# Gated masked cross-attention, then a routed squared-ReLU expert feed-forward with residuals

A Trainium2 kernel in raw Bass, and a series of changes to it. Each change is traced through the code, then its result is given.

A context loop over `NB` multiplies the context by `w_k` and `w_v` on the tensor engine, the scalar and vector engines split the results in `ps` into high and low float32r parts, and the sync engine stores them in DRAM. The main part then walks blocks of four 128-token tiles: the expert matmuls of block `B` are interleaved with normalisation, attention and routing for the tiles of block `B + 1`. Each float32 product is formed from three float32r matmuls, with expert weights split on the Pool engine into rings of three slots. PSUM banks 0 to 1 hold the expert sums, 2 to 4 the hidden rows and 5 to 7 the attention work. Counting semaphores order all engines, and several are given a starting count so that the first waits on free buffers are met.

## The inputs

The reference program's inputs, by name, type and shape:

~~~text
x: float32 [4, 1024, 256]
ctx_768: float32 [4, 154, 192]
mask_BxS2_bk0: bool [4, 154]
g_xattn: float32 [1]
g_ffn: float32 [1]
L0_xattn_W_q: float32 [256, 512]
L0_xattn_W_k: float32 [192, 512]
L0_xattn_W_v: float32 [192, 512]
L0_xattn_W_o: float32 [512, 256]
L0_xattn_b_o: float32 [256]
L0_ffn_gate_w: float32 [32, 256]
L0_ffn_e_bias: float32 [32]
L0_ffn_up_w: float32 [32, 128, 256]
L0_ffn_down_w: float32 [32, 256, 128]
L0_ffn_shared_up_w: float32 [512, 256]
L0_ffn_shared_down_w: float32 [256, 512]
~~~

## The kernel

This version passes the check below.

~~~python
from contextlib import ExitStack
import concourse.bass as bass
from concourse import mybir
F32 = mybir.dt.float32
F32R = mybir.dt.float32r
BF16 = mybir.dt.bfloat16
I32 = mybir.dt.int32
U32 = mybir.dt.uint32
U8 = mybir.dt.uint8
ALU = mybir.AluOpType
ACT = mybir.ActivationFunctionType
AX_X = mybir.AxisListType.X
P = 128
EPS = 1e-5
BIG = 3.0e38
RSQRT_MAGIC = 1597463007.0
ROUTED_SCALE = 2.5
def flamingo_block(nc, x, ctx_t, mask, g_xattn, g_ffn, w_q, w_k, w_v, w_o, b_o, gate_t, e_bias,
                   w_moe, eye, iota, out):
    n_tok, D = x.shape
    NB, CD, J = ctx_t.shape
    INNER = w_q.shape[1]
    DH = 64
    NH = INNER // DH
    SCALE = float(DH) ** -0.5
    KC = D // P
    MC = INNER // P
    NE = e_bias.shape[0]
    NG, GE, TOPG, TOPK = 8, NE // 8, 4, 6
    NX = w_moe.shape[1]
    EW = KC * P
    BT = 512
    TB = BT // P
    N_BLK = n_tok // BT
    XT = NX // TB
    BLK_B = n_tok // NB // BT
    BANK_H = (3, 3, 2)
    HJ = NH * J
    NCH = -(-HJ // P)
    AV = [(m, c) for m in range(MC) for c in range(NCH)
          if c * P < (2 * m + 2) * J and (c + 1) * P > 2 * m * J]
    NAV = len(AV)
    WIN = P + J + P
    RING = 3
    assert XT % RING == 0 and NX == TB * XT
    x_tiles = x.rearrange("(t p) d -> t p d", p=P)
    out_blk = out.rearrange("(b t p) d -> b p t d", p=P, t=TB)
    comb_dram = nc.dram_tensor("combine_weights", [NX, n_tok], F32, kind="Internal").ap()
    kd_hi = nc.dram_tensor("keys_hi", [NB, P, NH * J], F32, kind="Internal").ap()
    kd_lo = nc.dram_tensor("keys_lo", [NB, P, NH * J], F32, kind="Internal").ap()
    vd_hi = nc.dram_tensor("values_hi", [NB, P, NAV * P], F32, kind="Internal").ap()
    vd_lo = nc.dram_tensor("values_lo", [NB, P, NAV * P], F32, kind="Internal").ap()
    with ExitStack() as ctx:
        def sb(name, shape, dt):
            return ctx.enter_context(nc.sbuf_tensor(name, shape, dt))
        def sem(name):
            return ctx.enter_context(nc.semaphore(name))
        ps = ctx.enter_context(nc.psum_tensor("ps", [P, 8, 512], F32))
        acc = ps[:, 0:2, :]
        hid = ps[:, 2:5, :]
        att = ps[:, 5:8, :]
        w_raw = sb("w_raw", [P, NX, 2 * EW], F32)
        wu_hi = sb("wu_hi", [P, RING, EW], F32R)
        wu_lo = sb("wu_lo", [P, RING, EW], F32R)
        wd_hi = sb("wd_hi", [P, RING, EW], F32R)
        wd_lo = sb("wd_lo", [P, RING, EW], F32R)
        wq_hi = sb("wq_hi", [P, KC * INNER], F32R)
        wq_lo = sb("wq_lo", [P, KC * INNER], F32R)
        wo_hi = sb("wo_hi", [P, MC * D], F32R)
        wo_lo = sb("wo_lo", [P, MC * D], F32R)
        gate_hi = sb("gate_hi", [P, KC, P], F32R)
        gate_lo = sb("gate_lo", [P, KC, P], F32R)
        k_hi = sb("k_hi", [P, NH, J], F32R)
        k_lo = sb("k_lo", [P, NH, J], F32R)
        v_hi = sb("v_hi", [P, NAV * P], F32R)
        v_lo = sb("v_lo", [P, NAV * P], F32R)
        ident = sb("ident", [P, P], F32)
        iota_f = sb("iota_f", [P, NE], F32)
        bias_e = sb("bias_e", [P, NE], F32)
        bias_o = sb("bias_o", [P, D], F32)
        gates = sb("gates", [P, 2], F32)
        tanh_g = sb("tanh_g", [P, 2], F32)
        mask_u8 = sb("mask_u8", [P, NB, J], U8)
        mask_add = sb("mask_add", [P, NB, J], BF16)
        row0 = sb("row0", [P, P], BF16)
        ones = sb("ones", [P, EW], F32)
        ones_row = sb("ones_row", [NX - NE, 512], F32)
        gate_raw = sb("gate_raw", [P, KC, NE], F32)
        x_in = sb("x_in", [P, D], F32)
        x_n = sb("x_n", [P, D], F32)
        x1t_hi = sb("x1t_hi", [P, EW], F32R)
        x1t_lo = sb("x1t_lo", [P, EW], F32R)
        q_hi = sb("q_hi", [P, INNER], F32R)
        q_lo = sb("q_lo", [P, INNER], F32R)
        prob = sb("prob", [P, NCH * P], F32)
        pt_hi = sb("pt_hi", [P, NCH * P], F32R)
        pt_lo = sb("pt_lo", [P, NCH * P], F32R)
        at_hi, at_lo = q_hi, q_lo
        nmax = sb("nmax", [P, NH], F32)
        psum_exp = sb("psum_exp", [P, NH], F32)
        rsum = sb("rsum", [P, NH], F32)
        ln_s = sb("ln_s", [P, 16], F32)
        ln_i = sb("ln_i", [P, 2], I32)
        x1 = sb("x1", [P, 2, TB, D], F32)
        x2t_hi = sb("x2t_hi", [P, 2, KC, BT], F32R)
        x2t_lo = sb("x2t_lo", [P, 2, KC, BT], F32R)
        lt_sb = sb("lt_sb", [P, P], F32)
        exp_l = sb("exp_l", [P, NE], F32)
        score = sb("score", [P, NE], F32)
        biased = sb("biased", [P, NE], F32)
        grp = sb("grp", [P, 96], F32)
        grp_i = sb("grp_i", [P, 16], U32)
        hot_g = sb("hot_g", [P, TOPG, NG], F32)
        masked = sb("masked", [P, NE], F32)
        hot = sb("hot", [P, TOPK, NE], F32)
        sel = sb("sel", [P, NE], F32)
        weighted = sb("weighted", [P, NE], F32)
        comb = sb("comb", [P, P], F32)
        comb_t = sb("comb_t", [NE, P], F32)
        comb_b = sb("comb_b", [P, RING, BT], F32)
        act_f = sb("act_f", [P, RING, BT], F32)
        act_hi = sb("act_hi", [P, RING, BT], F32R)
        act_lo = sb("act_lo", [P, RING, BT], F32R)
        y_t = act_f[:, 0:KC, :]
        raw_a = act_f[:, :, :].rearrange("p a b -> p (a b)")
        raw_b = comb_b[:, :, :].rearrange("p a b -> p (a b)")
        raw_c = x1[:, :, :, :].rearrange("p a t d -> p (a t d)")
        ctx_raw = prob[:, 0:NB * 2 * J].rearrange("p (b c j) -> p b c j", b=NB, c=2)
        wk_hi = act_hi[:, :, :].rearrange("p a b -> p (a b)")[:, 0:2 * INNER]
        wk_lo = act_lo[:, :, :].rearrange("p a b -> p (a b)")[:, 0:2 * INNER]
        wv_hi = x2t_hi[:, 1, :, :].rearrange("p a b -> p (a b)")
        wv_lo = x2t_lo[:, 1, :, :].rearrange("p a b -> p (a b)")
        win_hi = x2t_hi[:, 0, :, :].rearrange("p a b -> p (a b)")[:, 0:2 * WIN].rearrange("p (c w) -> p c w", c=2)
        win_lo = x2t_lo[:, 0, :, :].rearrange("p a b -> p (a b)")[:, 0:2 * WIN].rearrange("p (c w) -> p c w", c=2)
        s_zero = sem("rows_cleared")
        s_const = sem("constants_loaded")
        s_wa = sem("attention_weights_loaded")
        s_wm = sem("expert_weights_loaded")
        s_ones = sem("ones_ready")
        s_mask = sem("mask_ready")
        s_tanh = sem("tanh_ready")
        s_split = sem("attention_weights_split")
        s_win = sem("context_split")
        s_kvp = sem("keys_values_in_psum")
        s_kvh = sem("keys_values_hi")
        s_kvl = sem("keys_values_lo")
        s_kvs = sem("keys_values_stored")
        s_x = sem("x_loaded")
        s_kv = sem("keys_values_loaded")
        s_xn = sem("normed")
        s_xt = sem("normed_t_psum")
        s_xth = sem("normed_t_hi")
        s_xtl = sem("normed_t_lo")
        s_q = sem("q_psum")
        s_qh = sem("q_hi_ready")
        s_ql = sem("q_lo_ready")
        s_s = sem("scores_psum")
        s_nm = sem("max_ready")
        s_p = sem("exp_ready")
        s_pn = sem("prob_ready")
        s_pt = sem("prob_t_psum")
        s_pth = sem("prob_t_hi")
        s_ptl = sem("prob_t_lo")
        s_a = sem("heads_psum")
        s_ah = sem("heads_hi")
        s_al = sem("heads_lo")
        s_o = sem("attn_out_psum")
        s_x1 = sem("residual_ready")
        s_lt = sem("logits_t_psum")
        s_lts = sem("logits_t_sbuf")
        s_l = sem("logits_psum")
        s_e = sem("logits_exp")
        s_c = sem("combine_ready")
        s_ct = sem("combine_t_psum")
        s_cts = sem("combine_t_sbuf")
        s_cd = sem("combine_stored")
        s_wu = sem("up_staged")
        s_wd = sem("down_staged")
        s_cb = [sem(f"combine_row_{i}") for i in range(RING)]
        s_up = sem("hidden_psum")
        s_sq = sem("squared")
        s_g = sem("weighted_hidden")
        s_gh = sem("hidden_hi")
        s_gl = sem("hidden_lo")
        s_dn = sem("down_done")
        s_y = sem("sum_t_sbuf")
        s_yt = sem("sum_psum")
        s_out = sem("output_ready")
        s_st = sem("output_stored")
        s_x1free = sem("residual_free")
        block = ctx.enter_context(nc.Block())
        def three(o, l_hi, l_lo, r_hi, r_lo, start, stop):
            nc.tensor.matmul(o, l_hi, r_lo, start=start, stop=False, skip_group_check=True)
            nc.tensor.matmul(o, l_lo, r_hi, start=False, stop=False, skip_group_check=True)
            return nc.tensor.matmul(o, l_hi, r_hi, start=False, stop=stop, skip_group_check=True)
        @block.sync
        def _(sp):
            sp.sem_inc(s_x1free, 1)
            for dst, src in ((ident[:], eye), (iota_f[:], iota),
                             (bias_e[:], e_bias.partition_broadcast(P)),
                             (bias_o[:], b_o.partition_broadcast(P)),
                             (gates[:, 0:1], g_xattn.partition_broadcast(P)),
                             (gates[:, 1:2], g_ffn.partition_broadcast(P)),
                             (gate_raw[:], gate_t.rearrange("(c p) e -> p c e", p=P))):
                sp.dma_start(dst, src).then_inc(s_const, 16)
            sp.wait_ge(s_zero, 1)
            sp.dma_start(mask_u8[0:1, :, :], mask.rearrange("(a b) j -> a b j", a=1)).then_inc(s_const, 16)
            half = CD - P
            for dst, src in (
                (raw_a[:, 0:INNER], w_k[0:P, :]), (raw_a[0:half, INNER:2 * INNER], w_k[P:CD, :]),
                (raw_b[:, 0:INNER], w_v[0:P, :]), (raw_b[0:half, INNER:2 * INNER], w_v[P:CD, :]),
                (ctx_raw[:, :, 0, :], ctx_t[:, 0:P, :].rearrange("b p j -> p b j")),
                (ctx_raw[0:half, :, 1, :], ctx_t[:, P:CD, :].rearrange("b p j -> p b j")),
                (raw_c[:, 0:KC * INNER].rearrange("p (c n) -> p c n", c=KC), w_q.rearrange("(c p) n -> p c n", p=P)),
            ):
                sp.dma_start(dst, src).then_inc(s_wa, 16)
            sp.wait_ge(s_split, 1)
            sp.dma_start(raw_a[:, 0:MC * D].rearrange("p (c n) -> p c n", c=MC),
                         w_o.rearrange("(c p) n -> p c n", p=P)).then_inc(s_wa, 16)
            sp.wait_ge(s_ones, 1)
            sp.dma_start(comb_dram[NE:NX, :].rearrange("e (a n) -> e a n", n=512),
                         ones_row[:, :].unsqueeze(1).broadcast_to([NX - NE, n_tok // 512, 512])).then_inc(s_cd, 16)
            with sp.Fori(0, NB) as b:
                sp.wait_ge(s_kvl, 6 * b + 12)
                for dst, src in ((kd_hi, k_hi[:, :, :].rearrange("p a b -> p (a b)")),
                                 (kd_lo, k_lo[:, :, :].rearrange("p a b -> p (a b)")),
                                 (vd_hi, v_hi[:]), (vd_lo, v_lo[:])):
                    sp.dma_start(dst[b], src.bitcast(F32)).then_inc(s_kvs, 16)
            sp.wait_ge(s_kvs, 64 * NB)
            for e0 in range(0, NX, 12):
                sp.dma_start(w_raw[:, e0:e0 + 12, :], w_moe[:, e0:e0 + 12, :]).then_inc(s_wm, 16)
            def load_context(b):
                for dst, src in ((k_hi[:, :, :].rearrange("p a b -> p (a b)"), kd_hi),
                                 (k_lo[:, :, :].rearrange("p a b -> p (a b)"), kd_lo),
                                 (v_hi[:], vd_hi), (v_lo[:], vd_lo)):
                    sp.dma_start(dst.bitcast(F32), src[b]).then_inc(s_kv, 16)
            def load_x(T):
                sp.wait_ge(s_x1, T + 1)
                sp.dma_start(x_in[:], x_tiles[T]).then_inc(s_x, 16)
            def store_combine(T):
                sp.wait_ge(s_cts, T + 2)
                sp.wait_ge(s_cd, 16 * T + 16)
                sp.dma_start(comb_dram[0:NE, bass.ds(T * P, P)], comb_t[:]).then_inc(s_cd, 16)
            def load_row(B, t, k):
                X = NX * B + XT * t + k
                sp.wait_ge(s_g, X + 1)
                sp.dma_start(comb_b[:, k % RING, :],
                             comb_dram[XT * t + k, bass.ds(B * BT, BT)].partition_broadcast(P)
                             ).then_inc(s_cb[k % RING], 16)
            def tile_step(B, t, first, attend):
                T = TB * (B + 1) + t
                if attend:
                    load_x(T)
                for k in range(XT):
                    load_row(B, t, k)
                    if attend and k == 2 and not first:
                        store_combine(T - 1)
            def store_block(B):
                sp.wait_ge(s_out, 2 * B + 4)
                sp.dma_start(out_blk[B], x1[:, bass.ds(B % 2, 1), :, :].rearrange("p a t d -> p (a t) d")
                             ).then_inc(s_st, 16)
                sp.wait_ge(s_st, 16 * B + 16)
                sp.sem_inc(s_x1free, 1)
            load_context(0)
            with sp.Fori(0, TB) as t:
                load_x(t)
                store_combine(t)
            def moe_block(B, attend):
                if attend:
                    b = sp.snap((B + 1) // BLK_B)
                    sp.wait_ge(s_a, TB * B + TB)
                    load_context(b)
                sp.wait_ge(s_cd, 16 * (TB * B + TB) + 16)
                tile_step(B, 0, True, attend)
                with sp.Fori(1, TB) as t:
                    tile_step(B, t, False, attend)
                if attend:
                    store_combine(TB * (B + 1) + TB - 1)
                store_block(B)
            with sp.Fori(0, N_BLK - 1) as B:
                moe_block(B, True)
            moe_block(N_BLK - 1, False)
        @block.gpsimd
        def _(pool):
            nc.gpsimd.memset(ones[:], 1.0)
            pool.drain()
            pool.wait_ge(s_wm, 16 * 3)
            def stage(X, e, k, first_col, hi, lo, s_free, s_lo):
                raw = w_raw[:, bass.ds(e, 1), first_col:first_col + EW].rearrange("p a n -> p (a n)")
                r = k % RING
                pool.wait_ge(s_free, X + 1)
                nc.gpsimd.tensor_tensor(hi[:, r, :], raw, ones[:], ALU.mult)
                pool.drain()
                nc.gpsimd.tensor_tensor(lo[:, r, :], raw, hi[:, r, :].bitcast(F32), ALU.subtract).then_inc(s_lo, 1)
            with pool.Fori(0, N_BLK) as B:
                with pool.Fori(0, TB) as t:
                    for k in range(XT):
                        X = NX * B + XT * t + k
                        stage(X, XT * t + k, k, 0, wu_hi, wu_lo, s_up, s_wu)
                        stage(X, XT * t + k, k, EW, wd_hi, wd_lo, s_dn, s_wd)
        @block.scalar
        def _(act):
            act.wait_ge(s_const, 16 * 8)
            nc.scalar.activation(tanh_g[:], gates[:], ACT.Tanh).then_inc(s_tanh, 1)
            with act.Fori(0, NB) as b:
                act.wait_ge(s_kvp, 2 * b + 3)
                for m in range(MC):
                    src = ps[:, m // 3, (m % 3) * J:(m % 3 + 1) * J]
                    nc.scalar.activation(k_hi[0:64, 2 * m, :], src[0:64, :], ACT.Copy)
                    i = nc.scalar.activation(k_hi[64:P, 2 * m + 1, :], src[64:P, :], ACT.Copy)
                    if m >= 2:
                        i.then_inc(s_kvh, 1)
                act.wait_ge(s_kvp, 2 * b + 4)
                for j in range(4):
                    n = min(4, NAV - 4 * j) * P
                    nc.scalar.activation(v_hi[:, 512 * j:512 * j + n], ps[:, 2 + j, 0:n], ACT.Copy).then_inc(s_kvh, 1)
            act.sem_inc(s_cts, 1)
            def normed_t(T, ln):
                n = 2 * T + ln + 1
                act.wait_ge(s_xt, n)
                if ln == 0:
                    nc.scalar.activation(x1t_hi[:], att[:, 0, 0:EW], ACT.Copy).then_inc(s_xth, 1)
                else:
                    dst = x2t_hi[:, bass.ds(T // TB % 2, 1), :, bass.ds(T % TB * P, P)].rearrange("p a c n -> p (a c) n")
                    nc.scalar.activation(dst, att[:, 2, 0:EW].rearrange("p (c n) -> p c n", c=KC), ACT.Copy).then_inc(s_xth, 1)
            def q_part(T):
                act.wait_ge(s_q, T + 1)
                nc.scalar.activation(q_hi[:], att[:, 1, :], ACT.Copy).then_inc(s_qh, 1)
            def exps(T):
                h = 0
                for bank, nh in enumerate(BANK_H):
                    act.wait_ge(s_nm, 3 * T + bank + 1)
                    for i in range(nh):
                        ins = nc.scalar.activation(prob[:, h * J:(h + 1) * J], att[:, bank, i * J:(i + 1) * J], ACT.Exp,
                                                   bias=nmax[:, h:h + 1], scale=SCALE, accum_out=psum_exp[:, h:h + 1])
                        h += 1
                    ins.then_inc(s_p, 1)
            def prob_t(T):
                for bank in range(3):
                    n = min(4, NCH - 4 * bank) * P
                    act.wait_ge(s_pt, 3 * T + bank + 1)
                    nc.scalar.activation(pt_hi[:, 512 * bank:512 * bank + n], att[:, bank, 0:n], ACT.Copy).then_inc(s_pth, 1)
            def heads(T):
                act.wait_ge(s_a, T + 1)
                nc.scalar.activation(at_hi[:], att[:, 0, :], ACT.Copy).then_inc(s_ah, 1)
            def logits_t(T):
                act.wait_ge(s_lt, T + 1)
                nc.scalar.activation(lt_sb[:], att[:, 1, 256:384], ACT.Copy).then_inc(s_lts, 1)
            def logits_exp(T):
                act.wait_ge(s_l, T + 1)
                nc.scalar.activation(exp_l[:], att[:, 1, 384:384 + NE], ACT.Exp, scale=-1.0).then_inc(s_e, 1)
            def combine_t(T):
                act.wait_ge(s_ct, T + 1)
                act.wait_ge(s_cd, 16 * T + 16)
                nc.scalar.activation(comb_t[:], att[0:NE, 2, 256:384], ACT.Copy).then_inc(s_cts, 1)
            def hidden_hi(X, k):
                act.wait_ge(s_g, X + 4)
                nc.scalar.activation(act_hi[:, k % RING, :], act_f[:, k % RING, :], ACT.Copy).then_inc(s_gh, 1)
            def hidden(X, k):
                a = act_f[:, k % RING, :]
                act.wait_ge(s_up, X + 4)
                nc.scalar.activation(a, hid[:, k % RING, :], ACT.Relu)
                act.drain()
                nc.scalar.activation(a, a, ACT.Square).then_inc(s_sq, 1)
            def tile_step(B, t, first, attend):
                T = TB * (B + 1) + t
                for k in range(XT):
                    X = NX * B + XT * t + k
                    if not (first and k == 0):
                        hidden_hi(X - 1, (k - 1) % RING)
                    hidden(X, k)
                    if not attend:
                        continue
                    if k == 0:
                        if not first:
                            logits_exp(T - 1)
                        normed_t(T, 0)
                    if k == 1:
                        q_part(T)
                    if k == 2:
                        if not first:
                            combine_t(T - 1)
                        exps(T)
                    if k == 4:
                        prob_t(T)
                    if k == 5:
                        heads(T)
                    if k == 7:
                        normed_t(T, 1)
                    if k == 8:
                        logits_t(T)
            with act.Fori(0, TB) as t:
                normed_t(t, 0)
                q_part(t)
                exps(t)
                prob_t(t)
                heads(t)
                normed_t(t, 1)
                logits_t(t)
                logits_exp(t)
                combine_t(t)
            def moe_block(B, attend):
                tile_step(B, 0, True, attend)
                with act.Fori(1, TB) as t:
                    tile_step(B, t, False, attend)
                hidden_hi(NX * B + NX - 1, (NX - 1) % RING)
                if attend:
                    T = TB * (B + 1) + TB - 1
                    logits_exp(T)
                act.wait_ge(s_dn, NX * B + NX + 3)
                for c in range(KC):
                    nc.scalar.activation(y_t[:, c, :], acc[:, c, :], ACT.Copy, scale=tanh_g[:, 1:2]).then_inc(s_y, 1)
                if attend:
                    combine_t(T)
            with act.Fori(0, N_BLK - 1) as B:
                moe_block(B, True)
            moe_block(N_BLK - 1, False)
        @block.vector
        def _(dve):
            V = nc.vector
            V.memset(raw_a[:, INNER:2 * INNER], 0.0)
            V.memset(raw_b[:, INNER:2 * INNER], 0.0)
            V.memset(ctx_raw[:], 0.0)
            V.memset(mask_u8[:], 1)
            V.memset(prob[:, HJ:NCH * P], 0.0)
            V.memset(k_hi[:].bitcast(F32), 0.0)
            V.memset(k_lo[:].bitcast(F32), 0.0)
            V.memset(gate_hi[:].bitcast(F32), 0.0)
            V.memset(gate_lo[:].bitcast(F32), 0.0)
            V.memset(win_hi[:].bitcast(F32), 0.0)
            V.memset(win_lo[:].bitcast(F32), 0.0)
            V.memset(comb[:], 0.0)
            V.memset(row0[:], 0.0)
            dve.drain()
            V.memset(row0[0:1, :], 1.0)
            V.memset(ones_row[:], 1.0).then_inc(s_ones, 1)
            dve.drain()
            V.memset(nmax[:], 0.0).then_inc(s_zero, 1)
            dve.sem_inc(s_g, 3)
            dve.sem_inc(s_x1, 1)
            dve.sem_inc(s_kvl, 6)
            dve.sem_inc(s_out, 2)
            def split(dst_hi, dst_lo, raw):
                V.tensor_copy(dst_hi, raw)
                dve.drain()
                return V.tensor_tensor(dst_lo, raw, dst_hi.bitcast(F32), ALU.subtract)
            dve.wait_ge(s_const, 16 * 8)
            V.tensor_scalar(mask_add[:], mask_u8[:], -1.0, BIG, ALU.add, ALU.mult).then_inc(s_mask, 1)
            split(gate_hi[:, :, 0:NE], gate_lo[:, :, 0:NE], gate_raw[:])
            dve.wait_ge(s_wa, 16 * 7)
            split(wk_hi, wk_lo, raw_a[:, 0:2 * INNER]).then_inc(s_split, 1)
            split(wv_hi, wv_lo, raw_b[:, 0:2 * INNER])
            split(wq_hi[:], wq_lo[:], raw_c[:, 0:KC * INNER])
            with dve.Fori(0, NB) as b:
                dve.wait_ge(s_kvp, 2 * b + 2)
                split(win_hi[:, :, P:P + J], win_lo[:, :, P:P + J],
                      ctx_raw[:, bass.ds(b, 1), :, :].rearrange("p a c j -> p (a c) j")).then_inc(s_win, 1)
                for m in range(MC):
                    src = ps[:, m // 3, (m % 3) * J:(m % 3 + 1) * J]
                    if m == 0:
                        dve.wait_ge(s_kvh, 6 * b + 1)
                    if m == 3:
                        dve.wait_ge(s_kvh, 6 * b + 2)
                    V.tensor_tensor(k_lo[0:64, 2 * m, :], src[0:64, :], k_hi[0:64, 2 * m, :].bitcast(F32), ALU.subtract)
                    i = V.tensor_tensor(k_lo[64:P, 2 * m + 1, :], src[64:P, :], k_hi[64:P, 2 * m + 1, :].bitcast(F32), ALU.subtract)
                    if m >= 2:
                        i.then_inc(s_kvl, 1)
                for j in range(4):
                    n = min(4, NAV - 4 * j) * P
                    dve.wait_ge(s_kvh, 6 * b + 3 + j)
                    V.tensor_tensor(v_lo[:, 512 * j:512 * j + n], ps[:, 2 + j, 0:n],
                                    v_hi[:, 512 * j:512 * j + n].bitcast(F32), ALU.subtract).then_inc(s_kvl, 1)
                dve.wait_ge(s_kvs, 64 * b + 64)
            dve.wait_ge(s_wa, 16 * 8)
            split(wo_hi[:], wo_lo[:], raw_a[:, 0:MC * D]).then_inc(s_split, 1)
            def norm(T, ln, src):
                st, mv = ln_s[:, 0:6], ln_s[:, 6:8]
                ve, y, a = ln_s[:, 8:9], ln_s[:, 9:10], ln_s[:, 10:11]
                V.bn_stats(st, src)
                dve.drain()
                V.bn_aggr(mv, st)
                dve.drain()
                V.tensor_scalar(ve, mv[:, 1:2], EPS, None, ALU.add)
                dve.drain()
                V.tensor_scalar(ln_i[:, 0:1], ve.bitcast(I32), 1, None, ALU.logical_shift_right)
                dve.drain()
                V.tensor_scalar(y.bitcast(I32), ln_i[:, 0:1], -1.0, RSQRT_MAGIC, ALU.mult, ALU.add)
                dve.drain()
                for _ in range(4):
                    V.scalar_tensor_tensor(a, y, ve, y, ALU.mult, ALU.mult)
                    dve.drain()
                    V.tensor_scalar(a, a, -0.5, 1.5, ALU.mult, ALU.add)
                    dve.drain()
                    V.tensor_tensor(y, y, a, ALU.mult)
                    dve.drain()
                V.tensor_scalar(x_n[:], src, mv[:, 0:1], y, ALU.subtract, ALU.mult).then_inc(s_xn, 1)
            def norm_in(T):
                dve.wait_ge(s_x, 16 * T + 16)
                norm(T, 0, x_in[:])
            def normed_t(T, ln):
                dve.wait_ge(s_xth, 2 * T + ln + 1)
                if ln == 0:
                    V.tensor_tensor(x1t_lo[:], att[:, 0, 0:EW], x1t_hi[:].bitcast(F32), ALU.subtract).then_inc(s_xtl, 1)
                else:
                    par, col = T // TB % 2, T % TB * P
                    hi = x2t_hi[:, bass.ds(par, 1), :, bass.ds(col, P)].rearrange("p a c n -> p (a c) n")
                    lo = x2t_lo[:, bass.ds(par, 1), :, bass.ds(col, P)].rearrange("p a c n -> p (a c) n")
                    V.tensor_tensor(lo, att[:, 2, 0:EW].rearrange("p (c n) -> p c n", c=KC), hi.bitcast(F32),
                                    ALU.subtract).then_inc(s_xtl, 1)
            def q_part(T):
                dve.wait_ge(s_qh, T + 1)
                V.tensor_tensor(q_lo[:], att[:, 1, :], q_hi[:].bitcast(F32), ALU.subtract).then_inc(s_ql, 1)
            def maxima(T):
                h = 0
                for bank, nh in enumerate(BANK_H):
                    dve.wait_ge(s_s, 3 * T + bank + 1)
                    V.tensor_reduce(rsum[:, h:h + nh], att[:, bank, 0:nh * J].rearrange("p (a j) -> p a j", a=nh),
                                    op=ALU.max, axis=AX_X)
                    dve.drain()
                    V.tensor_scalar(nmax[:, h:h + nh], rsum[:, h:h + nh], -SCALE, None, ALU.mult).then_inc(s_nm, 1)
                    h += nh
            def normalise(T):
                dve.wait_ge(s_p, 3 * T + 3)
                V.reciprocal(rsum[:], psum_exp[:])
                dve.drain()
                p3 = prob[:, 0:HJ].rearrange("p (h j) -> p h j", h=NH)
                V.tensor_tensor(p3, p3, rsum[:].unsqueeze(2).broadcast_to([P, NH, J]), ALU.mult).then_inc(s_pn, 1)
            def prob_t(T):
                for bank in range(3):
                    n = min(4, NCH - 4 * bank) * P
                    dve.wait_ge(s_pth, 3 * T + bank + 1)
                    V.tensor_tensor(pt_lo[:, 512 * bank:512 * bank + n], att[:, bank, 0:n],
                                    pt_hi[:, 512 * bank:512 * bank + n].bitcast(F32), ALU.subtract).then_inc(s_ptl, 1)
            def heads(T):
                dve.wait_ge(s_ah, T + 1)
                V.tensor_tensor(at_lo[:], att[:, 0, :], at_hi[:].bitcast(F32), ALU.subtract).then_inc(s_al, 1)
            def residual(T, blk):
                dst = x1[:, bass.ds(T // TB % 2, 1), bass.ds(T % TB, 1), :].rearrange("p a t d -> p (a t d)")
                dve.wait_ge(s_o, T + 1)
                dve.wait_ge(s_x1free, blk if blk is not None else 1)
                V.tensor_tensor(x_n[:], att[:, 1, 0:D], bias_o[:], ALU.add)
                dve.drain()
                V.scalar_tensor_tensor(dst, x_n[:], tanh_g[:, 0:1], x_in[:], ALU.mult, ALU.add).then_inc(s_x1, 1)
                dve.drain()
                norm(T, 1, dst)
            def router(T):
                dve.wait_ge(s_e, T + 1)
                V.tensor_scalar(score[:], exp_l[:], 1.0, None, ALU.add)
                dve.drain()
                V.reciprocal(score[:], score[:])
                dve.drain()
                V.tensor_tensor(biased[:], score[:], bias_e[:], ALU.add)
                dve.drain()
                mx, mn = grp[:, 0:16], grp[:, 16:32]
                V.tensor_tensor(mx, biased[:, 0:NE:2], biased[:, 1:NE:2], ALU.max)
                V.tensor_tensor(mn, biased[:, 0:NE:2], biased[:, 1:NE:2], ALU.min)
                dve.drain()
                first, other, low = grp[:, 32:40], grp[:, 40:48], grp[:, 48:56]
                V.tensor_tensor(first, mx[:, 0:16:2], mx[:, 1:16:2], ALU.max)
                V.tensor_tensor(other, mx[:, 0:16:2], mx[:, 1:16:2], ALU.min)
                V.tensor_tensor(low, mn[:, 0:16:2], mn[:, 1:16:2], ALU.max)
                dve.drain()
                V.tensor_tensor(other, other, low, ALU.max)
                dve.drain()
                V.tensor_tensor(first, first, other, ALU.add)
                dve.drain()
                best, idx_g = grp[:, 56:64], grp[:, 64:72]
                V.max(best, first)
                dve.drain()
                V.max_index(grp_i[:, 0:8], best, first)
                dve.drain()
                V.tensor_copy(idx_g, grp_i[:, 0:8])
                dve.drain()
                V.tensor_tensor(hot_g[:], iota_f[:, 0:NG].unsqueeze(1).broadcast_to([P, TOPG, NG]),
                                idx_g[:, 0:TOPG].unsqueeze(2).broadcast_to([P, TOPG, NG]), ALU.is_equal)
                dve.drain()
                V.tensor_reduce(low, hot_g[:].rearrange("p k g -> p g k"), op=ALU.max, axis=AX_X)
                dve.drain()
                V.tensor_tensor(masked[:].rearrange("p (g e) -> p g e", g=NG), biased[:].rearrange("p (g e) -> p g e", g=NG),
                                low.unsqueeze(2).broadcast_to([P, NG, GE]), ALU.mult)
                dve.drain()
                V.tensor_scalar(masked[:], masked[:], 0.0, None, ALU.add)
                dve.drain()
                V.max(best, masked[:])
                dve.drain()
                V.max_index(grp_i[:, 8:16], best, masked[:])
                dve.drain()
                V.tensor_copy(idx_g, grp_i[:, 8:16])
                dve.drain()
                V.tensor_tensor(hot[:], iota_f[:].unsqueeze(1).broadcast_to([P, TOPK, NE]),
                                idx_g[:, 0:TOPK].unsqueeze(2).broadcast_to([P, TOPK, NE]), ALU.is_equal)
                dve.drain()
                V.tensor_reduce(sel[:], hot[:].rearrange("p k e -> p e k"), op=ALU.max, axis=AX_X)
                dve.drain()
                total = grp[:, 72:73]
                V.tensor_tensor_reduce(out=weighted[:], in0=sel[:], in1=score[:], scale=1.0, scalar=0.0,
                                       op0=ALU.mult, op1=ALU.add, accum_out=total)
                dve.drain()
                V.tensor_scalar(total, total, 1e-20, None, ALU.add)
                dve.drain()
                V.reciprocal(total, total)
                dve.drain()
                V.tensor_scalar(comb[:, 0:NE], weighted[:], total, ROUTED_SCALE, ALU.mult, ALU.mult).then_inc(s_c, 1)
            def hidden_lo(X, k):
                r = k % RING
                dve.wait_ge(s_gh, X + 1)
                V.tensor_tensor(act_lo[:, r, :], act_f[:, r, :], act_hi[:, r, :].bitcast(F32), ALU.subtract).then_inc(s_gl, 1)
            def hidden(X, B, t, k):
                r = k % RING
                dve.wait_ge(s_sq, X + 1)
                dve.wait_ge(s_cb[r], 16 * ((NX // RING) * B + (XT // RING) * t + k // RING + 1))
                V.tensor_tensor(act_f[:, r, :], act_f[:, r, :], comb_b[:, r, :], ALU.mult).then_inc(s_g, 1)
            def tile_step(B, t, first, attend):
                T = TB * (B + 1) + t
                for k in range(XT):
                    X = NX * B + XT * t + k
                    if not (first and k == 0):
                        hidden_lo(X - 1, (k - 1) % RING)
                    hidden(X, B, t, k)
                    if not attend:
                        continue
                    if k == 0:
                        if not first:
                            router(T - 1)
                        norm_in(T)
                        normed_t(T, 0)
                    if k == 1:
                        q_part(T)
                    if k == 2:
                        maxima(T)
                    if k == 3:
                        normalise(T)
                    if k == 4:
                        prob_t(T)
                    if k == 5:
                        heads(T)
                    if k == 6:
                        residual(T, B + 1)
                    if k == 7:
                        normed_t(T, 1)
            dve.wait_ge(s_tanh, 1)
            with dve.Fori(0, TB) as t:
                norm_in(t)
                normed_t(t, 0)
                q_part(t)
                maxima(t)
                normalise(t)
                prob_t(t)
                heads(t)
                residual(t, None)
                normed_t(t, 1)
                router(t)
            def moe_block(B, attend):
                tile_step(B, 0, True, attend)
                with dve.Fori(1, TB) as t:
                    tile_step(B, t, False, attend)
                hidden_lo(NX * B + NX - 1, (NX - 1) % RING)
                if attend:
                    router(TB * (B + 1) + TB - 1)
                for j in range(2):
                    dst = x1[:, bass.ds(B % 2, 1), 2 * j:2 * j + 2, :].rearrange("p a t d -> p (a t d)")
                    dve.wait_ge(s_yt, 2 * B + j + 1)
                    V.tensor_tensor(dst, acc[:, j, :], dst, ALU.add).then_inc(s_out, 1)
            with dve.Fori(0, N_BLK - 1) as B:
                moe_block(B, True)
            moe_block(N_BLK - 1, False)
        @block.tensor
        def _(pe):
            pe.sem_inc(s_up, 3)
            pe.sem_inc(s_dn, 3)
            pe.sem_inc(s_kvp, 2)
            pe.wait_ge(s_split, 1)
            with pe.Fori(0, NB) as b:
                pe.wait_ge(s_win, b + 1)
                pe.wait_ge(s_kvl, 6 * b + 6)
                for m in range(MC):
                    o = ps[:, m // 3, (m % 3) * J:(m % 3 + 1) * J]
                    for c in range(2):
                        w = slice(c * INNER + m * P, c * INNER + (m + 1) * P)
                        ins = three(o, wk_hi[:, w], wk_lo[:, w], win_hi[:, c, P:P + J], win_lo[:, c, P:P + J], c == 0, c == 1)
                ins.then_inc(s_kvp, 1)
                for n, (m, ch) in enumerate(AV):
                    for i in range(2):
                        h = 2 * m + i
                        at = P + min(max(ch * P - h * J, -P), J)
                        o = ps[:, 2 + n // 4, n % 4 * P + i * DH:n % 4 * P + (i + 1) * DH]
                        for c in range(2):
                            w = slice(c * INNER + h * DH, c * INNER + (h + 1) * DH)
                            ins = three(o, win_hi[:, c, at:at + P], win_lo[:, c, at:at + P], wv_hi[:, w], wv_lo[:, w], c == 0, c == 1)
                ins.then_inc(s_kvp, 1)
            pe.wait_ge(s_kvl, 6 * NB + 6)
            pe.wait_ge(s_split, 2)
            pe.wait_ge(s_mask, 1)
            def normed_t(T, ln):
                pe.wait_ge(s_xn, 2 * T + ln + 1)
                for c in range(KC):
                    ins = nc.tensor.transpose(att[:, 2 * ln, c * P:(c + 1) * P], x_n[:, c * P:(c + 1) * P], ident[:])
                ins.then_inc(s_xt, 1)
            def q_part(T):
                pe.wait_ge(s_xtl, 2 * T + 1)
                for m in range(MC):
                    for c in range(KC):
                        w = slice(c * INNER + m * P, c * INNER + (m + 1) * P)
                        f = slice(c * P, (c + 1) * P)
                        ins = three(att[:, 1, m * P:(m + 1) * P], wq_hi[:, w], wq_lo[:, w], x1t_hi[:, f], x1t_lo[:, f], c == 0, c == KC - 1)
                ins.then_inc(s_q, 1)
            def scores(T, b):
                pe.wait_ge(s_ql, T + 1)
                pe.wait_ge(s_cts, T + 1)
                h = 0
                for bank, nh in enumerate(BANK_H):
                    for i in range(nh):
                        o = att[:, bank, i * J:(i + 1) * J]
                        f = slice(h // 2 * P, (h // 2 + 1) * P)
                        nc.tensor.matmul(o, row0[:], mask_add[:, bass.ds(b, 1), :].rearrange("p a j -> p (a j)"),
                                         start=True, stop=False, skip_group_check=True)
                        ins = three(o, q_hi[:, f], q_lo[:, f], k_hi[:, h, :], k_lo[:, h, :], False, True)
                        h += 1
                    ins.then_inc(s_s, 1)
            def prob_t(T):
                pe.wait_ge(s_pn, T + 1)
                for c in range(NCH):
                    ins = nc.tensor.transpose(att[:, c // 4, c % 4 * P:(c % 4 + 1) * P], prob[:, c * P:(c + 1) * P], ident[:])
                    if c % 4 == 3 or c == NCH - 1:
                        ins.then_inc(s_pt, 1)
            def heads(T):
                pe.wait_ge(s_ptl, 3 * T + 3)
                for n, (m, c) in enumerate(AV):
                    f, r = slice(n * P, (n + 1) * P), slice(c * P, (c + 1) * P)
                    ins = three(att[:, 0, m * P:(m + 1) * P], v_hi[:, f], v_lo[:, f], pt_hi[:, r], pt_lo[:, r],
                                n == 0 or AV[n - 1][0] != m, n == NAV - 1 or AV[n + 1][0] != m)
                ins.then_inc(s_a, 1)
            def attn_out(T):
                pe.wait_ge(s_al, T + 1)
                for m in range(MC):
                    f, w = slice(m * P, (m + 1) * P), slice(m * D, (m + 1) * D)
                    ins = three(att[:, 1, 0:D], at_hi[:, f], at_lo[:, f], wo_hi[:, w], wo_lo[:, w], m == 0, m == MC - 1)
                ins.then_inc(s_o, 1)
            def logits_t(T):
                pe.wait_ge(s_xtl, 2 * T + 2)
                par, col = T // TB % 2, T % TB * P
                for c in range(KC):
                    hi = x2t_hi[:, bass.ds(par, 1), c, bass.ds(col, P)].rearrange("p a n -> p (a n)")
                    lo = x2t_lo[:, bass.ds(par, 1), c, bass.ds(col, P)].rearrange("p a n -> p (a n)")
                    ins = three(att[:, 1, 256:384], gate_hi[:, c, :], gate_lo[:, c, :], hi, lo, c == 0, c == KC - 1)
                ins.then_inc(s_lt, 1)
            def logits(T):
                pe.wait_ge(s_lts, T + 1)
                nc.tensor.transpose(att[:, 1, 384:512], lt_sb[:], ident[:]).then_inc(s_l, 1)
            def combine_t(T):
                pe.wait_ge(s_c, T + 1)
                nc.tensor.transpose(att[:, 2, 256:384], comb[:], ident[:]).then_inc(s_ct, 1)
            def up(X, B, k):
                r = k % RING
                pe.wait_ge(s_wu, X + 1)
                for c in range(KC):
                    w = slice(c * P, (c + 1) * P)
                    hi = x2t_hi[:, bass.ds(B % 2, 1), c, :].rearrange("p a n -> p (a n)")
                    lo = x2t_lo[:, bass.ds(B % 2, 1), c, :].rearrange("p a n -> p (a n)")
                    ins = three(hid[:, r, :], wu_hi[:, r, w], wu_lo[:, r, w], hi, lo, c == 0, c == KC - 1)
                ins.then_inc(s_up, 1)
            def down(X, k, start, stop):
                r = k % RING
                pe.wait_ge(s_wd, X + 1)
                pe.wait_ge(s_gl, X + 1)
                for c in range(KC):
                    w = slice(c * P, (c + 1) * P)
                    ins = three(acc[:, c, :], wd_hi[:, r, w], wd_lo[:, r, w], act_hi[:, r, :], act_lo[:, r, :], start, stop)
                ins.then_inc(s_dn, 1)
            def tile_step(B, t, first, attend):
                T = TB * (B + 1) + t
                for k in range(XT):
                    X = NX * B + XT * t + k
                    up(X, B, k)
                    if first and k == 2:
                        pe.wait_ge(s_out, 2 * B + 2)
                    if not first or k >= 2:
                        down(X - 2, (k - 2) % RING, first and k == 2, False)
                    if not attend:
                        continue
                    if k == 0:
                        if not first:
                            logits(T - 1)
                        normed_t(T, 0)
                    if k == 1:
                        if not first:
                            pe.wait_ge(s_e, T)
                        q_part(T)
                    if k == 2:
                        if not first:
                            combine_t(T - 1)
                        scores(T, (B + 1) // BLK_B)
                    if k == 4:
                        prob_t(T)
                    if k == 5:
                        heads(T)
                    if k == 6:
                        attn_out(T)
                    if k == 7:
                        normed_t(T, 1)
                    if k == 8:
                        logits_t(T)
            pe.wait_ge(s_kv, 64)
            with pe.Fori(0, TB) as t:
                normed_t(t, 0)
                q_part(t)
                scores(t, 0)
                prob_t(t)
                heads(t)
                attn_out(t)
                normed_t(t, 1)
                logits_t(t)
                logits(t)
                combine_t(t)
            def moe_block(B, attend):
                pe.wait_ge(s_xtl, 2 * TB * B + 2 * TB)
                if attend:
                    pe.wait_ge(s_kv, 64 * B + 128)
                tile_step(B, 0, True, attend)
                with pe.Fori(1, TB) as t:
                    tile_step(B, t, False, attend)
                for e in (NX - 2, NX - 1):
                    down(NX * B + e, e, False, e == NX - 1)
                if attend:
                    T = TB * (B + 1) + TB - 1
                    logits(T)
                pe.wait_ge(s_y, 2 * B + 2)
                for i in range(TB):
                    for c in range(KC):
                        ins = nc.tensor.transpose(acc[:, i // 2, i % 2 * D + c * P:i % 2 * D + (c + 1) * P],
                                                  y_t[:, c, i * P:(i + 1) * P], ident[:])
                    if i % 2:
                        ins.then_inc(s_yt, 1)
                if attend:
                    combine_t(TB * (B + 1) + TB - 1)
            with pe.Fori(0, N_BLK - 1) as B:
                moe_block(B, True)
            moe_block(N_BLK - 1, False)
_INS = ["x", "ctx_t", "mask", "g_xattn", "g_ffn", "w_q", "w_k", "w_v", "w_o", "b_o", "gate_t", "e_bias",
        "w_moe", "eye", "iota"]
def kernel(x, ctx_768, mask_BxS2_bk0, g_xattn, g_ffn, L0_xattn_W_q, L0_xattn_W_k, L0_xattn_W_v, L0_xattn_W_o,
           L0_xattn_b_o, L0_ffn_gate_w, L0_ffn_e_bias, L0_ffn_up_w, L0_ffn_down_w, L0_ffn_shared_up_w,
           L0_ffn_shared_down_w):
    import numpy as np
    import concourse.bacc as bacc
    from concourse.bass_utils import run_bass_kernel_spmd
    x = np.asarray(x)
    shape = x.shape
    d = shape[-1]
    up, down = np.asarray(L0_ffn_up_w), np.asarray(L0_ffn_down_w)
    part = up.shape[1]
    sup = np.asarray(L0_ffn_shared_up_w).reshape(-1, part, d)
    sdn = np.asarray(L0_ffn_shared_down_w).reshape(d, -1, part).transpose(1, 0, 2)
    ups = np.concatenate([up, sup])
    downs = np.concatenate([down, sdn])
    ups = ups.transpose(2, 0, 1).reshape(d // P, P, -1, part).transpose(1, 2, 0, 3).reshape(P, -1, d)
    downs = downs.transpose(2, 0, 1)
    arrays = {
        "x": x.reshape(-1, d),
        "ctx_t": np.asarray(ctx_768).transpose(0, 2, 1),
        "mask": np.asarray(mask_BxS2_bk0),
        "g_xattn": np.asarray(g_xattn), "g_ffn": np.asarray(g_ffn),
        "w_q": np.asarray(L0_xattn_W_q), "w_k": np.asarray(L0_xattn_W_k), "w_v": np.asarray(L0_xattn_W_v),
        "w_o": np.asarray(L0_xattn_W_o), "b_o": np.asarray(L0_xattn_b_o),
        "gate_t": np.asarray(L0_ffn_gate_w).T, "e_bias": np.asarray(L0_ffn_e_bias),
        "w_moe": np.concatenate([ups, downs], axis=2),
        "eye": np.eye(P, dtype=np.float32),
        "iota": np.tile(np.arange(len(L0_ffn_gate_w), dtype=np.float32), (P, 1)),
    }
    nc = bacc.Bacc("TRN2", target_bir_lowering=False, num_devices=1)
    feeds, args = {}, []
    for name in _INS:
        a = np.ascontiguousarray(arrays[name])
        feeds[f"in_{name}"] = a
        args.append(nc.dram_tensor(f"in_{name}", a.shape, mybir.dt.from_np(a.dtype), kind="ExternalInput").ap())
    out = nc.dram_tensor("out", arrays["x"].shape, F32, kind="ExternalOutput").ap()
    flamingo_block(nc, *args, out)
    r = run_bass_kernel_spmd(nc, [feeds], core_ids=[0])
    return r.results[0]["out"].reshape(shape)
~~~

## The check

Each version is built for the chip and then run in the instruction-level simulator with its race detector on. The run must end, and the outputs must be finite and agree with the reference within bounds. A version can fail by a data race (a PSUM bank conflict among them), a semaphore race, a deadlock, NaN or inf, wrong values, a read of memory that it has not written, or a refusal by the build. The simulator fills memory that was never written with NaN and refuses most reads of bytes that still belong to an earlier tile.

## Change 1, to the kernel above

~~~diff
--- before.py
+++ after.py
@@ -83,7 +83,6 @@
         mask_u8 = sb("mask_u8", [P, NB, J], U8)
         mask_add = sb("mask_add", [P, NB, J], BF16)
         row0 = sb("row0", [P, P], BF16)
-        ones = sb("ones", [P, EW], F32)
         ones_row = sb("ones_row", [NX - NE, 512], F32)
         gate_raw = sb("gate_raw", [P, KC, NE], F32)
         x_in = sb("x_in", [P, D], F32)
@@ -174,7 +173,9 @@
         s_ct = sem("combine_t_psum")
         s_cts = sem("combine_t_sbuf")
         s_cd = sem("combine_stored")
+        s_wuh = sem("up_hi_staged")
         s_wu = sem("up_staged")
+        s_wdh = sem("down_hi_staged")
         s_wd = sem("down_staged")
         s_cb = [sem(f"combine_row_{i}") for i in range(RING)]
         s_up = sem("hidden_psum")
@@ -221,12 +222,13 @@
             sp.dma_start(comb_dram[NE:NX, :].rearrange("e (a n) -> e a n", n=512),
                          ones_row[:, :].unsqueeze(1).broadcast_to([NX - NE, n_tok // 512, 512])).then_inc(s_cd, 16)
             with sp.Fori(0, NB) as b:
-                sp.wait_ge(s_kvl, 6 * b + 12)
+                sp.wait_ge(s_kvh, 6 * b + 6)
+                sp.wait_ge(s_kvl, 6 * b + 6)
                 for dst, src in ((kd_hi, k_hi[:, :, :].rearrange("p a b -> p (a b)")),
                                  (kd_lo, k_lo[:, :, :].rearrange("p a b -> p (a b)")),
                                  (vd_hi, v_hi[:]), (vd_lo, v_lo[:])):
                     sp.dma_start(dst[b], src.bitcast(F32)).then_inc(s_kvs, 16)
-            sp.wait_ge(s_kvs, 64 * NB)
+                sp.wait_ge(s_kvs, 64 * b + 64)
             for e0 in range(0, NX, 12):
                 sp.dma_start(w_raw[:, e0:e0 + 12, :], w_moe[:, e0:e0 + 12, :]).then_inc(s_wm, 16)
             def load_context(b):
@@ -267,9 +269,8 @@
                 store_combine(t)
             def moe_block(B, attend):
                 if attend:
-                    b = sp.snap((B + 1) // BLK_B)
                     sp.wait_ge(s_a, TB * B + TB)
-                    load_context(b)
+                    load_context((B + 1) // BLK_B)
                 sp.wait_ge(s_cd, 16 * (TB * B + TB) + 16)
                 tile_step(B, 0, True, attend)
                 with sp.Fori(1, TB) as t:
@@ -282,35 +283,33 @@
             moe_block(N_BLK - 1, False)
         @block.gpsimd
         def _(pool):
-            nc.gpsimd.memset(ones[:], 1.0)
-            pool.drain()
             pool.wait_ge(s_wm, 16 * 3)
-            def stage(X, e, k, first_col, hi, lo, s_free, s_lo):
+            def stage(X, e, k, first_col, hi, lo, s_free, s_hi, s_lo):
                 raw = w_raw[:, bass.ds(e, 1), first_col:first_col + EW].rearrange("p a n -> p (a n)")
                 r = k % RING
                 pool.wait_ge(s_free, X + 1)
-                nc.gpsimd.tensor_tensor(hi[:, r, :], raw, ones[:], ALU.mult)
-                pool.drain()
+                nc.gpsimd.tensor_scalar(hi[:, r, :], raw, 1.0, 1.0, ALU.mult, ALU.mult).then_inc(s_hi, 1)
+                pool.wait_ge(s_hi, X + 1)
                 nc.gpsimd.tensor_tensor(lo[:, r, :], raw, hi[:, r, :].bitcast(F32), ALU.subtract).then_inc(s_lo, 1)
             with pool.Fori(0, N_BLK) as B:
                 with pool.Fori(0, TB) as t:
                     for k in range(XT):
                         X = NX * B + XT * t + k
-                        stage(X, XT * t + k, k, 0, wu_hi, wu_lo, s_up, s_wu)
-                        stage(X, XT * t + k, k, EW, wd_hi, wd_lo, s_dn, s_wd)
+                        stage(X, XT * t + k, k, 0, wu_hi, wu_lo, s_up, s_wuh, s_wu)
+                        stage(X, XT * t + k, k, EW, wd_hi, wd_lo, s_dn, s_wdh, s_wd)
         @block.scalar
         def _(act):
             act.wait_ge(s_const, 16 * 8)
             nc.scalar.activation(tanh_g[:], gates[:], ACT.Tanh).then_inc(s_tanh, 1)
             with act.Fori(0, NB) as b:
-                act.wait_ge(s_kvp, 2 * b + 3)
+                act.wait_ge(s_kvp, 2 * b + 1)
                 for m in range(MC):
                     src = ps[:, m // 3, (m % 3) * J:(m % 3 + 1) * J]
                     nc.scalar.activation(k_hi[0:64, 2 * m, :], src[0:64, :], ACT.Copy)
                     i = nc.scalar.activation(k_hi[64:P, 2 * m + 1, :], src[64:P, :], ACT.Copy)
                     if m >= 2:
                         i.then_inc(s_kvh, 1)
-                act.wait_ge(s_kvp, 2 * b + 4)
+                act.wait_ge(s_kvp, 2 * b + 2)
                 for j in range(4):
                     n = min(4, NAV - 4 * j) * P
                     nc.scalar.activation(v_hi[:, 512 * j:512 * j + n], ps[:, 2 + j, 0:n], ACT.Copy).then_inc(s_kvh, 1)
@@ -437,8 +436,7 @@
             dve.drain()
             V.memset(nmax[:], 0.0).then_inc(s_zero, 1)
             dve.sem_inc(s_g, 3)
-            dve.sem_inc(s_x1, 1)
-            dve.sem_inc(s_kvl, 6)
+            dve.sem_inc(s_x1, 0 + 1)
             dve.sem_inc(s_out, 2)
             def split(dst_hi, dst_lo, raw):
                 V.tensor_copy(dst_hi, raw)
@@ -452,7 +450,7 @@
             split(wv_hi, wv_lo, raw_b[:, 0:2 * INNER])
             split(wq_hi[:], wq_lo[:], raw_c[:, 0:KC * INNER])
             with dve.Fori(0, NB) as b:
-                dve.wait_ge(s_kvp, 2 * b + 2)
+                dve.wait_ge(s_kvp, 2 * b)
                 split(win_hi[:, :, P:P + J], win_lo[:, :, P:P + J],
                       ctx_raw[:, bass.ds(b, 1), :, :].rearrange("p a c j -> p (a c) j")).then_inc(s_win, 1)
                 for m in range(MC):
@@ -668,11 +666,10 @@
         def _(pe):
             pe.sem_inc(s_up, 3)
             pe.sem_inc(s_dn, 3)
-            pe.sem_inc(s_kvp, 2)
             pe.wait_ge(s_split, 1)
             with pe.Fori(0, NB) as b:
                 pe.wait_ge(s_win, b + 1)
-                pe.wait_ge(s_kvl, 6 * b + 6)
+                pe.wait_ge(s_kvl, 6 * b)
                 for m in range(MC):
                     o = ps[:, m // 3, (m % 3) * J:(m % 3 + 1) * J]
                     for c in range(2):
@@ -688,7 +685,7 @@
                             w = slice(c * INNER + h * DH, c * INNER + (h + 1) * DH)
                             ins = three(o, win_hi[:, c, at:at + P], win_lo[:, c, at:at + P], wv_hi[:, w], wv_lo[:, w], c == 0, c == 1)
                 ins.then_inc(s_kvp, 1)
-            pe.wait_ge(s_kvl, 6 * NB + 6)
+            pe.wait_ge(s_kvl, 6 * NB)
             pe.wait_ge(s_split, 2)
             pe.wait_ge(s_mask, 1)
             def normed_t(T, ln):
@@ -858,7 +855,7 @@
     arrays = {
         "x": x.reshape(-1, d),
         "ctx_t": np.asarray(ctx_768).transpose(0, 2, 1),
-        "mask": np.asarray(mask_BxS2_bk0),
+        "mask": np.asarray(mask_BxS2_bk0).view(np.uint8),
         "g_xattn": np.asarray(g_xattn), "g_ffn": np.asarray(g_ffn),
         "w_q": np.asarray(L0_xattn_W_q), "w_k": np.asarray(L0_xattn_W_k), "w_v": np.asarray(L0_xattn_W_v),
         "w_o": np.asarray(L0_xattn_W_o), "b_o": np.asarray(L0_xattn_b_o),
~~~

The change drops the starting increments of `s_kvp` and `s_kvl`, rebases their waits, stages weights without `ones`, and adjusts the store waits, `load_context` and the mask's type. Two things are to be checked: whether every rebased `s_kvp` and `s_kvl` wait names the same event as before, and whether `s_wuh` and `s_wdh` order each `hi` write before the `lo` subtraction that reads it.

`s_kvp` now starts at 0 and gains 2 per context iteration: keys of `b` end at 2b + 1, values at 2b + 2. Those are the scalar engine's two waits. The vector engine's `2 * b` means both groups of b − 1 have read `win_hi` and `win_lo`. `s_kvl` gains 2 + 4 = 6 per iteration, so without its starting 6, `6 * b` on the tensor engine and `6 * b + 6` at the stores name the last subtraction of b − 1 and of `b`. At b = 0 the vector engine's `2 * b` and the tensor engine's `6 * b` ask for 0.

`s_wuh` and `s_wdh` rise once per `X`, on the instruction that writes `hi`, so `X + 1` is met only when that write completes. The subtraction that reads `hi` stands behind that wait. Two factors of 1.0 give the product `ones` gave, and no line reads `ones`.

The sync engine's `64 * b + 64` waits for stores already issued. `load_context` gets the same index. A DMA from SP cannot cast, so the mask loaded into `mask_u8` is one byte wide and its view keeps shape and bytes.

Verdict: it passes the check.

Result: the version passed the check.

## Change 2, to the kernel above

~~~diff
--- before.py
+++ after.py
@@ -221,7 +221,8 @@
             sp.dma_start(comb_dram[NE:NX, :].rearrange("e (a n) -> e a n", n=512),
                          ones_row[:, :].unsqueeze(1).broadcast_to([NX - NE, n_tok // 512, 512])).then_inc(s_cd, 16)
             with sp.Fori(0, NB) as b:
-                sp.wait_ge(s_kvl, 6 * b + 12)
+                sp.wait_ge(s_kvh, 6 * b + 6)
+                sp.wait_ge(s_kvl, 6 * b + 6)
                 for dst, src in ((kd_hi, k_hi[:, :, :].rearrange("p a b -> p (a b)")),
                                  (kd_lo, k_lo[:, :, :].rearrange("p a b -> p (a b)")),
                                  (vd_hi, v_hi[:]), (vd_lo, v_lo[:])):
@@ -303,14 +304,14 @@
             act.wait_ge(s_const, 16 * 8)
             nc.scalar.activation(tanh_g[:], gates[:], ACT.Tanh).then_inc(s_tanh, 1)
             with act.Fori(0, NB) as b:
-                act.wait_ge(s_kvp, 2 * b + 3)
+                act.wait_ge(s_kvp, 2 * b + 1)
                 for m in range(MC):
                     src = ps[:, m // 3, (m % 3) * J:(m % 3 + 1) * J]
                     nc.scalar.activation(k_hi[0:64, 2 * m, :], src[0:64, :], ACT.Copy)
                     i = nc.scalar.activation(k_hi[64:P, 2 * m + 1, :], src[64:P, :], ACT.Copy)
                     if m >= 2:
                         i.then_inc(s_kvh, 1)
-                act.wait_ge(s_kvp, 2 * b + 4)
+                act.wait_ge(s_kvp, 2 * b + 2)
                 for j in range(4):
                     n = min(4, NAV - 4 * j) * P
                     nc.scalar.activation(v_hi[:, 512 * j:512 * j + n], ps[:, 2 + j, 0:n], ACT.Copy).then_inc(s_kvh, 1)
@@ -437,8 +438,7 @@
             dve.drain()
             V.memset(nmax[:], 0.0).then_inc(s_zero, 1)
             dve.sem_inc(s_g, 3)
-            dve.sem_inc(s_x1, 1)
-            dve.sem_inc(s_kvl, 6)
+            dve.sem_inc(s_x1, 0 + 1)
             dve.sem_inc(s_out, 2)
             def split(dst_hi, dst_lo, raw):
                 V.tensor_copy(dst_hi, raw)
@@ -452,7 +452,7 @@
             split(wv_hi, wv_lo, raw_b[:, 0:2 * INNER])
             split(wq_hi[:], wq_lo[:], raw_c[:, 0:KC * INNER])
             with dve.Fori(0, NB) as b:
-                dve.wait_ge(s_kvp, 2 * b + 2)
+                dve.wait_ge(s_kvp, 2 * b)
                 split(win_hi[:, :, P:P + J], win_lo[:, :, P:P + J],
                       ctx_raw[:, bass.ds(b, 1), :, :].rearrange("p a c j -> p (a c) j")).then_inc(s_win, 1)
                 for m in range(MC):
@@ -668,11 +668,10 @@
         def _(pe):
             pe.sem_inc(s_up, 3)
             pe.sem_inc(s_dn, 3)
-            pe.sem_inc(s_kvp, 2)
             pe.wait_ge(s_split, 1)
             with pe.Fori(0, NB) as b:
                 pe.wait_ge(s_win, b + 1)
-                pe.wait_ge(s_kvl, 6 * b + 6)
+                pe.wait_ge(s_kvl, 6 * b)
                 for m in range(MC):
                     o = ps[:, m // 3, (m % 3) * J:(m % 3 + 1) * J]
                     for c in range(2):
@@ -688,7 +687,7 @@
                             w = slice(c * INNER + h * DH, c * INNER + (h + 1) * DH)
                             ins = three(o, win_hi[:, c, at:at + P], win_lo[:, c, at:at + P], wv_hi[:, w], wv_lo[:, w], c == 0, c == 1)
                 ins.then_inc(s_kvp, 1)
-            pe.wait_ge(s_kvl, 6 * NB + 6)
+            pe.wait_ge(s_kvl, 6 * NB)
             pe.wait_ge(s_split, 2)
             pe.wait_ge(s_mask, 1)
             def normed_t(T, ln):
~~~

The change removes the starting increments of `s_kvp` and `s_kvl`, lowers their waits to match, and makes the key and value stores wait on `s_kvh` too. Two things are to be checked: whether every `s_kvp` wait on the scalar and vector engines still names the same matmul group, and whether the stores read `k_hi`, `k_lo`, `v_hi` and `v_lo` only when complete.

`s_kvp` starts at 0, and the tensor engine adds one after the key group and one after the value group. Iteration `b` thus ends its keys at 2b + 1 and its values at 2b + 2, exactly the scalar engine's two waits. The vector engine's `2 * b` is reached when both groups of b − 1 have finished with `win_hi` and `win_lo`; at b = 0 it asks for 0, so `s_win` rises and the tensor engine, whose `s_kvl` wait is also 0, can start.

The scalar engine raises `s_kvh` at m = 2, at m = 3 and on four value copies, six per iteration. The vector engine raises `s_kvl` at the matching six places, so `6 * b + 6` on each is the last write of iteration `b`. The writes for m = 0 and 1, and the first of each pair for m = 2 and 3, carry no count, but stand ahead in queues that the Trainium skill's PSUM page calls strict FIFO. Rewriting is held too: `dve.wait_ge(s_kvs, 64 * b + 64)` precedes the next `s_win`, hence the next matmuls and copies. After the loop, `6 * NB` is all subtractions.

Verdict: it passes the check.

Result: the version passed the check.

## Change 3, to the kernel above

~~~diff
--- before.py
+++ after.py
@@ -688,7 +688,7 @@
                             w = slice(c * INNER + h * DH, c * INNER + (h + 1) * DH)
                             ins = three(o, win_hi[:, c, at:at + P], win_lo[:, c, at:at + P], wv_hi[:, w], wv_lo[:, w], c == 0, c == 1)
                 ins.then_inc(s_kvp, 1)
-            pe.wait_ge(s_kvl, 6 * NB + 6)
+            pe.wait_ge(s_kvl, 6 * NB)
             pe.wait_ge(s_split, 2)
             pe.wait_ge(s_mask, 1)
             def normed_t(T, ln):
@@ -858,7 +858,7 @@
     arrays = {
         "x": x.reshape(-1, d),
         "ctx_t": np.asarray(ctx_768).transpose(0, 2, 1),
-        "mask": np.asarray(mask_BxS2_bk0),
+        "mask": np.asarray(mask_BxS2_bk0).view(np.uint8),
         "g_xattn": np.asarray(g_xattn), "g_ffn": np.asarray(g_ffn),
         "w_q": np.asarray(L0_xattn_W_q), "w_k": np.asarray(L0_xattn_W_k), "w_v": np.asarray(L0_xattn_W_v),
         "w_o": np.asarray(L0_xattn_W_o), "b_o": np.asarray(L0_xattn_b_o),
~~~

The change lowers the tensor engine's `s_kvl` wait after the context loop to `6 * NB` and passes the mask as a `uint8` view. Two things are to be checked: whether the vector engine's last reads of `ps` are ordered before the tensor engine's later writes there, and whether the view keeps the shape and byte values that `mask_u8` expects.

`dve.sem_inc(s_kvl, 6)` is still there, and each iteration adds six, so the last subtraction brings `s_kvl` to 6·NB + 6. The tensor engine already asked for 6·NB at the top of iteration NB − 1, so the lowered wait covers nothing of that iteration. The line below it does. `pe.wait_ge(s_split, 2)` needs the `wo_hi` split, which the vector engine issues after its loop, and the loop ends with `s_kvs` at 64·NB. The last four stores behind that count are issued only once `s_kvl` reaches 6(NB − 1) + 12 = 6·NB + 6. All reads of `ps` are therefore complete, the scalar engine's included through `s_kvh`, before `normed_t(0, 0)` writes bank 5, one of the value banks 2 to 5.

The mask goes by `sp.dma_start` into `mask_u8`, a `U8` buffer. The Trainium skill's DMA page allows a cast only from GpSimd, so the host array's elements are one byte wide. A `uint8` view of them keeps the shape and every byte, and `mask_add` receives the same values.

Verdict: it passes the check.

Result: the version passed the check.

## Change 4, on top of change 1

~~~diff
--- before.py
+++ after.py
@@ -83,6 +83,7 @@
         mask_u8 = sb("mask_u8", [P, NB, J], U8)
         mask_add = sb("mask_add", [P, NB, J], BF16)
         row0 = sb("row0", [P, P], BF16)
+        ones = sb("ones", [P, EW], F32)
         ones_row = sb("ones_row", [NX - NE, 512], F32)
         gate_raw = sb("gate_raw", [P, KC, NE], F32)
         x_in = sb("x_in", [P, D], F32)
@@ -406,11 +407,10 @@
                 if attend:
                     T = TB * (B + 1) + TB - 1
                     logits_exp(T)
+                    combine_t(T)
                 act.wait_ge(s_dn, NX * B + NX + 3)
                 for c in range(KC):
                     nc.scalar.activation(y_t[:, c, :], acc[:, c, :], ACT.Copy, scale=tanh_g[:, 1:2]).then_inc(s_y, 1)
-                if attend:
-                    combine_t(T)
             with act.Fori(0, N_BLK - 1) as B:
                 moe_block(B, True)
             moe_block(N_BLK - 1, False)
~~~

The change declares the buffer `ones` again and moves the scalar engine's `combine_t(T)` at the end of `moe_block` ahead of the `y_t` copies. Two things are to be checked: whether `s_cd` shows `comb_t` free at the new position, and whether the tensor engine can raise `s_ct` to `T + 1` before the scalar engine raises `s_y` for that block.

The sync engine gives `s_cd` 16 for the rows of ones and 16 per `store_combine`. At the end of block 0, `T` is 4 + 3 = 7, and `combine_t(7)` needs 16 · 7 + 16 = 128. `store_combine(6)`, issued in the last tile step, brings the count to exactly that, so `comb_t` is free. The redeclared `ones` is used by no line.

`s_ct` is raised by the tensor engine's `combine_t`: four times in the opening loop for T = 0 to 3, and three times in the tile steps of block 0 for T = 4, 5 and 6. The count is 7. The eighth comes at the end of the tensor engine's `moe_block`, behind `pe.wait_ge(s_y, 2 * B + 2)`, which asks for 2.

`s_y` is raised only by the scalar engine's two `y_t` copies, and these now stand behind `combine_t(7)`, whose `act.wait_ge(s_ct, T + 1)` asks for 8. The scalar engine waits at 7 of 8 for the tensor engine, which waits at 0 of 2 for the scalar engine. Neither can move.

Verdict: it deadlocks.

Result: the version deadlocked.

~~~text
DeadlockException: Deadlock detected!
simulate(): machine quiescent with 23 timeline(s) still parked — deadlock:
  Core 0: ACT waits for PE, PE waits for ACT.
  The program has branches, so an instruction said to be still to come may never run.
  Core 0: ACT is stuck at I-3927 (FusedRegOps, just before kernel.py:355): combine_t_psum (Sem139) is 7 and
~~~
